# A change to a kernel

A Trainium2 kernel in raw Bass. Each change is traced through the code before it is run; then its result is given, and at the end why.

## The inputs

From the reference program:

~~~python
kernel_name = 'mk_xattn_ffn_d1_seqx_r8_1d90e1'
~~~

The reference program's inputs, by name, type and shape:

~~~text
x: float32 [4, 256, 256]
ctx_512: float32 [4, 256, 64]
mask_SxS2_bk1: bool [256, 256]
mask_BxS2_bf0: bool [4, 256]
L0_xattn_Wq: float32 [64, 64]
L0_xattn_bq: float32 [64]
L0_xattn_Wk: float32 [64, 64]
L0_xattn_bk: float32 [64]
L0_ffn_Wr: float32 [64, 256]
L0_ffn_router_bias: float32 [64]
L0_ffn_affinity: float32 [64, 4]
L0_ffn_te_W1: float32 [128, 256]
L0_ffn_te_b1: float32 [128]
L0_ffn_te_W2: float32 [4, 128]
L0_ffn_te_b2: float32 [4]
L0_ffn_Wg: float32 [64, 256, 64]
L0_ffn_Wu: float32 [64, 256, 64]
L0_ffn_Wd: float32 [64, 64, 256]
L0_ffn_Sg: float32 [2, 256, 256]
L0_ffn_Su: float32 [2, 256, 256]
L0_ffn_Sd: float32 [2, 256, 256]
~~~

## The kernel

This version passes the check below. Parts that the changes do not touch are left out, as marked.

~~~python
from contextlib import ExitStack
from dataclasses import dataclass
from typing import Any
import concourse.bass as bass
from concourse import mybir
F32 = mybir.dt.float32
F16 = mybir.dt.float16
BF16 = mybir.dt.bfloat16
I32 = mybir.dt.int32
U32 = mybir.dt.uint32
U8 = mybir.dt.uint8
ALU = mybir.AluOpType
ACT = mybir.ActivationFunctionType
AX = mybir.AxisListType
P = 128
B, S, D = 4, 256, 256
H = 64
E, F, K, ND = 64, 64, 4, 4
NSH, HSH = 2, 256
N = B * S
NT = N // P
TPB = S // P
DC = D // P
HB = P // 2
NP = E // 2
MAXG = 64
MAXOV = MAXG // 2
U = 18
SLOTS = (NP + 2 * U) * P
WE = DC * 2 * F + D // 2
STEP = N
NJ = NT * K
GJ = 2 * K
BIG = 1e30
SENTINEL = -3e38
CHOSEN = 3e38
ROUND = 12582912.0
EPS = 1e-5
XB = 6
YB = 6
NC = 8
EARLY = 2
NR = NJ // GJ
LG_BANK = (4, 6)
LEAD = NP - U
@dataclass
class Tile:
    at: Any
    uses: Any
    col: int
    slot: int
    j: int
def static_tile(q):
    return Tile(q, q // XB, q % XB, q, q - NP)
def turn_tile(turn, j):
    return Tile(turn * U + (NP + j), turn * (U // XB) + (NP + j) // XB, (NP + j) % XB, NP + j - U if j >= 0 else NP + j, j)
def build_xattn_moe(nc, x, proj, amask, kmask, router, task, b2, rbias, shared, weights, out):
    z_dram = nc.dram_tensor("z_rows", (N, D), F32, kind="Internal").ap()
    y_dram = nc.dram_tensor("y_slots", (SLOTS, D), I32, kind="Internal").ap()
    with ExitStack() as ctx:
        def sb(name, shape, dt=F32):
            return ctx.enter_context(nc.sbuf_tensor(name, shape, dt))
        def sem(name):
            return ctx.enter_context(nc.semaphore(name))
        w_sb = sb("w_sb", [P, E, WE])
        shared_sb = sb("shared_sb", [P, NSH * 2 * DC * HSH + NSH * DC * D])
        sgu_sb = shared_sb[:, 0:NSH * 2 * DC * HSH].rearrange("p (i g c h) -> p i g c h", i=NSH, g=2, c=DC)
# ... lines 68 to 82 left out
        hsh = sb("hsh", [P, NSH * DC, N])
        qc = hsh[:, 0:2, :].rearrange("p a n -> p (a n)").rearrange("p (i d) -> p i d", d=D)
        mb = hsh[:, 2:4, :].rearrange("p a (b s) -> p a b s", b=B)
        qkT = sb("qkT", [P, 2, N])
        sgu_v = qkT[:, :, :].rearrange("p a (r n) -> p a r n", r=2)
        sc = sb("sc", [P, 2, TPB, S])
        kneg = z[:, 0:B, :].rearrange("p b t -> p (b t)")
        aneg = z[:, B:B + TPB, :]
        xg = sb("xg", [P, XB, D])
        xgT = sb("xgT", [P, 2, DC, P])
        sg = sb("sg", [P, 2, F])
        hh = sb("hh", [P, 2, 2, F])
        hT = sb("hT", [P, 2, P])
        ysb = sb("ysb", [P, YB, D])
        tok_now = sb("tok_now", [P, U], U32)
        ident = sb("ident", [P, P])
        ones_bf = sb("ones_bf", [P, P], BF16)
        tri = sb("tri", [P, P], BF16)
        tri_less = sb("tri_less", [E, E], BF16)
        lanes = sb("lanes", [P, P, GJ], F16)
        expert_keys = sb("expert_keys", [P, E, GJ], F16)
        e_step = sb("e_step", [1, E], BF16)
# ... lines 105 to 154 left out
        pairs = [ctx.enter_context(nc.psum_tensor(f"pb{2 * i}", [P, 2, 512], F32)) for i in range(4)]
        pb = [pairs[i // 2][:, i % 2, :] for i in range(8)]
# ... lines 157 to 160 left out
        ld_over = [sem(f"ld_over{j}") for j in range(U)]
# ... lines 162 to 181 left out
        unit_ps, unit_sb, unit_h = sem("unit_ps"), sem("unit_sb"), sem("unit_h")
        got = [sem(f"got{n}") for n in range(XB)]
        xT_ps, xT_sb, tok_set, gu_ps, silu_ok, h_ok, hT_ps, hT_sb, y_ps, y_sb = (
            sem("xT_ps"), sem("xT_sb"), sem("tok_set"), sem("gu_ps"), sem("silu_ok"), sem("h_ok"), sem("hT_ps"),
            sem("hT_sb"), sem("y_ps"), sem("y_sb"))
        zeroed = sem("zeroed")
        y_out = [sem(f"y_out{n}") for n in range(YB // 2)]
        back = [sem(f"back{n}") for n in range(NC)]
        pick_ok, w_step = sem("pick_ok"), sem("w_step")
        down_ps, mixed, shared_in, out_ok = sem("down_ps"), sem("mixed"), sem("shared_in"), sem("out_ok")
        def x_rows(dram, b):
            return dram[b * S:(b + 1) * S, :].rearrange("(c p) d -> p c d", p=P)
        def turn_count(eng):
            eng.wait_ge(turns_step, 1)
            return eng.value_load(turns[0:1, 0:1], min_val=1, max_val=2)
        units = [(0, 0, 0), (0, 0, 1), (0, 1, 0), (1, 0, 0), (1, 1, 0), (0, 1, 1), (1, 0, 1), (1, 1, 1)]
        block = ctx.enter_context(nc.Block())
        def tiles(eng, step, lags):
            for s in range(NP):
                step(lambda lag: static_tile(s - lag) if s >= lag else None, s, None)
            n_turns = turn_count(eng)
            with eng.Fori(0, n_turns) as turn:
                for k in range(U):
                    step(lambda lag: turn_tile(turn, k - lag), k, turn)
            for k in range(lags - 1):
                step(lambda lag: turn_tile(n_turns, k - lag) if k < lag else None, None, n_turns)
            return n_turns
        @block.sync
        def _(sp):
            sp.dma_start(proj_sb[0:H, :], proj).then_inc(ld_proj, 16)
            sp.dma_start(xs[:, 0:TPB, :], x_rows(x, 0)).then_inc(ld_x[0], 16)
            sp.dma_start(kmask_sb[:, :], kmask.partition_broadcast(P)).then_inc(ld_kmask, 16)
            sp.dma_start(amask_sb[:, :, :], amask.rearrange("(c p) t -> p c t", p=P)).then_inc(ld_mask, 16)
            for b in range(1, B):
                sp.dma_start(xs[:, TPB * b:TPB * (b + 1), :], x_rows(x, b)).then_inc(ld_x[b], 16)
            sp.dma_start(router_sb[:, :], router).then_inc(ld_router, 16)
            sp.dma_start(aff_sb[:, :], task).then_inc(ld_task, 16)
            sp.dma_start(b2_sb[:, :], b2.partition_broadcast(B)).then_inc(ld_b2, 16)
            sp.dma_start(rb_sb[:, :], rbias.partition_broadcast(P)).then_inc(ld_rb, 16)
            sp.dma_start(shared_sb[:, :], shared).then_inc(ld_shared, 16)
            def load_weights(n):
                sp.dma_start(w_sb[:, 8 * n:8 * (n + 1), :],
                             weights[8 * n:8 * (n + 1), :, :].rearrange("e p n -> p e n")).then_inc(ld_w[n], 16)
            for n in range(4):
                load_weights(n)
            for b in range(B):
                sp.wait_ge(z_ok, TPB * (b + 1))
                sp.dma_start(x_rows(z_dram, b), z[:, TPB * b:TPB * (b + 1), :]).then_inc(z_out, 16)
                load_weights(4 + b)
            def experts_of(group):
                _, experts = nc.values_load_multi_w_load_instructions(
                    group_e[0:1, bass.ds(group, 4)], engines=[mybir.EngineType.SP], min_val=0, max_val=E - 1,
                    skip_runtime_bounds_check_because="VectorE has bounded the expert of every group by E - 1")
                return list(experts)
            def load_over(experts, j):
                for g, e in enumerate(experts):
                    sp.dma_start(w_sb[:, 2 * (LEAD + j) + g, :],
                                 weights[bass.ds(e, 1), :, :].rearrange("o p n -> p (o n)")).then_inc(ld_over[j], 16)
            def store_two(q):
                n = q % YB
                sp.wait_ge(y_sb, q + 2)
                sp.dma_start(y_dram[q * P:(q + 2) * P, :].rearrange("(u p) d -> p u d", p=P),
                             ysb[:, n:n + 2, :].bitcast(I32)).then_inc(y_out[n // 2], 16)
            def store_two_of(turn, k):
                n = (LEAD + k) % YB
                sp.wait_ge(y_sb, turn * U + (LEAD + k + 2))
                sp.dma_start(y_dram[bass.ds((turn * U + (LEAD + k)) * P, 2 * P), :].rearrange("(u p) d -> p u d", p=P),
                             ysb[:, n:n + 2, :].bitcast(I32)).then_inc(y_out[n // 2], 16)
            for q in range(0, LEAD, 2):
                store_two(q)
            sp.wait_ge(expert_ok, 2)
            n_turns = turn_count(sp)
            with sp.Fori(0, n_turns) as turn:
                for k in range(0, U, 2):
                    store_two_of(turn, k)
                    experts = experts_of(turn * (2 * U) + 2 * k)
                    load_over(experts[:2], k)
                    load_over(experts[2:], k + 1)
            for k in range(0, U, 2):
                store_two_of(n_turns, k)
            for i in range(NT):
                sp.wait_ge(mixed, (i + 1) * K)
                sp.wait_ge(shared_in, i + 1)
                sp.dma_start(out[i * P:(i + 1) * P, :], xs[:, i, :]).then_inc(out_ok, 16)
            sp.wait_ge(out_ok, 16 * NT)
        @block.gpsimd
        def _(pool):
            g = nc.gpsimd
            g.memset(mhalf[:, :], -0.5).then_inc(const_ok, 1)
            g.memset(warm[:, :], 0.0).then_inc(warm_ok, 1)
            g.memset(ident[:, :], 0.0).then_inc(const_ok, 1)
            g.memset(ones_bf[:, :], 1.0).then_inc(const_ok, 1)
            g.iota(lanes[:, :, :], [[1, P], [0, GJ]], base=0, channel_multiplier=0, allow_small_or_imprecise_dtypes=True).then_inc(const_ok, 1)
            g.iota(tok_no[:, :], [[P, NT]], base=-N, channel_multiplier=1, allow_small_or_imprecise_dtypes=True).then_inc(const_ok, 1)
            g.iota(e_step[:, :], [[STEP, E]], base=0, channel_multiplier=0, allow_small_or_imprecise_dtypes=True).then_inc(step_ok, 1)
            pool.wait_ge(const_ok, 3)
            g.affine_select(out=ident[:, :], in_=ident[:, :], compare_op=ALU.not_equal, fill=1.0, base=0,
                            pattern=[[-1, P]], channel_multiplier=1).then_inc(const_ok, 1)
            g.affine_select(out=tri[:, :], in_=ones_bf[:, :], compare_op=ALU.is_ge, fill=0.0, base=0,
# ... lines 281 to 285 left out
            def add_masks(b):
                if b == 0:
                    pool.wait_ge(aneg_ok, 1)
                    pool.wait_ge(mask_ok, 1)
                g.tensor_tensor(mb[:, :, b, :], aneg, kneg[:, b * S:(b + 1) * S].unsqueeze(1).broadcast_to([P, TPB, S]),
                                ALU.add).then_inc(mask_ok, 1)
# ... lines 292 to 310 left out
            for t in range(NP):
                n = t % XB
                if t >= XB:
                    pool.wait_ge(xT_ps, t - XB + 1)
                g.indirect_dma_start(xg[:, n, :], None, z_dram, bass.IndirectOffsetOnAxis(ap=tok[:, t:t + 1], axis=0),
                                     bounds_check=N - 1, oob_is_err=False).then_inc(got[n], 16)
# ... lines 317 to 330 left out
            for n in range(YB // 2):
                pool.wait_ge(y_out[n], n_turns * (16 * U // YB) + 16 * len(range(2 * n, NP, YB)))
            last_row = n_turns * (U * P) + (NP * P - 1)
            pool.wait_ge(slotf, 5)
            for j in range(NJ):
                if j >= NC:
                    pool.wait_ge(mixed, j - NC + 1)
                g.indirect_dma_start(z[:, j % NC, :].bitcast(I32), None, y_dram,
                                     bass.IndirectOffsetOnAxis(ap=slot_i[:, 0, j:j + 1].bitcast(U32), axis=0),
                                     bounds_check=last_row, oob_is_err=False).then_inc(back[j % NC], 16)
        def evac_zT(act, b):
            act.wait_ge(zT_ps, b + 1)
            for c in range(DC):
                nc.scalar.activation(zT[:, c, b * S:(b + 1) * S], pb[b][:, c * S:(c + 1) * S], ACT.Identity,
                                     accum_out=zsum[:, c, b:b + 1]).then_inc(zT_sb, 1)
        @block.scalar
        def _(act):
            a = nc.scalar
            for blk in range(2):
                if blk == 1:
                    act.wait_ge(ld_mask, 16)
                    a.activation(aneg, amask_sb[:, :, :], ACT.Identity, scale=-BIG).then_inc(aneg_ok, 1)
                act.wait_ge(proj_ps, blk + 1)
                for w in range(2):
                    a.activation(qkT[0:H, w, blk * 512:(blk + 1) * 512], pb[blk][w * H:(w + 1) * H, :], ACT.Identity,
                                 bias=proj_sb[0:H, N + 2 * H + w:N + 2 * H + w + 1]).then_inc(qk_sb, 1)
            def centre(b):
                act.wait_ge(nmr1_ok, b + 1)
                for i in range(TPB * b, TPB * (b + 1)):
                    a.activation(qc[:, i, :], xs[:, i, :], ACT.Identity, bias=nmr1[:, i:i + 1], scale=rstd1[:, i:i + 1]).then_inc(qc_ok, 1)
            def normalise(b):
                act.wait_ge(nmr2_ok, b + 1)
                for c in range(TPB):
                    i = TPB * b + c
                    a.activation(z[:, i, :], xs[:, i, :], ACT.Identity, bias=nmr2[:, i:i + 1], scale=rstd2[:, i:i + 1]).then_inc(z_ok, 1)
            centre(0)
            centre(1)
            for b in range(B):
                for c in range(TPB):
                    i = TPB * b + c
                    act.wait_ge(nmax_ok, b + 1)
                    a.activation(sc[:, b % 2, c, :], sc[:, b % 2, c, :], ACT.Exp, bias=nmax[:, i:i + 1],
                                 accum_out=ssum[:, i:i + 1]).then_inc(exp_ok, 1)
# ... lines 374 to 377 left out
                if b >= 2:
                    evac_zT(act, b - 2)
            act.wait_ge(warm_ok, 1)
            a.activation(warm[:, 1:2], warm[:, 0:1], ACT.Gelu)
            normalise(B - 1)
            evac_zT(act, B - 2)
            evac_zT(act, B - 1)
            act.wait_ge(h1_ps, 1)
            a.activation(h1[:, :], pb[5][:, 0:B], ACT.Gelu, bias=b1_sb, scale=1.0 / S).then_inc(h1_ok, 1)
            act.wait_ge(task_dve, 3)
            a.activation(tl[:, 1, :], tl[:, 0, :], ACT.Exp, bias=ts_[:, 1:2], accum_out=ts_[:, 2:3]).then_inc(task_exp, 1)
            for half in range(2):
                act.wait_ge(lb_ok, 2 + half)
                a.activation(logit[:, 4 * half:4 * half + 4, :],
                             pb[LG_BANK[half]][:, 0:4 * E].rearrange("p (i e) -> p i e", e=E), ACT.Identity).then_inc(logit_sb, 1)
            act.wait_ge(lsub_ok, 1)
            a.activation(logit[:, :, :], logit[:, :, :], ACT.Exp).then_inc(lexp_ok, 1)
            def unit(n):
                act.wait_ge(unit_ps, n + 1)
                if n >= 2:
                    act.wait_ge(unit_h, n - 1)
                bank = 2 * (n % 2)
                a.activation(sgu_v[:, 0, n % 2, :], pb[bank][:, :], ACT.Silu).then_inc(unit_sb, 1)
                if n < EARLY:
                    a.activation(sgu_v[:, 1, n % 2, :], pb[bank + 1][:, :], ACT.Identity).then_inc(unit_sb, 1)
            def value(r):
                act.wait_ge(lane_ok, r + 1)
                for c in range(GJ // K):
                    i = r * GJ // K + c
                    a.activation(lane_no[:, r, :, c * K:(c + 1) * K], oh_lane[:, r % 2, :, c * K:(c + 1) * K], ACT.Identity,
                                 scale=tok_no[:, i:i + 1]).then_inc(valued, 1)
            unit(0)
            for r in range(NR):
                value(r)
            for n in range(1, EARLY):
                unit(n)
            def step(which, s, turn):
                tile = which(3)
                if tile:
                    act.wait_ge(hT_ps, tile.at + 1)
                    a.activation(hT[:, tile.col % 2, :], pb[7][:, 0:P], ACT.Identity).then_inc(hT_sb, 1)
                tile = which(1)
                if tile:
                    n = tile.col % 2
                    act.wait_ge(gu_ps, tile.at + 1)
                    a.activation(sg[:, n, :], pb[2 + n][:, 0:F], ACT.Silu).then_inc(silu_ok, 1)
                tile = which(4)
                if tile:
                    act.wait_ge(y_ps, tile.at + 1)
                    if turn is not None or tile.at >= YB:
                        act.wait_ge(y_out[tile.col // 2], tile.uses * 16)
                    a.activation(ysb[:, tile.col, :].rearrange("p (c d) -> p c d", c=2), pairs[2][:, :, 0:P], ACT.Identity).then_inc(y_sb, 1)
            tiles(act, step, 5)
            for n in range(EARLY, len(units)):
                unit(n)
        @block.vector
        def _(dve):
            v = nc.vector
            v.memset(xg[:, :, :], 0.0).then_inc(zeroed, 1)
            v.memset(group_e[:, :], 0).then_inc(expert_ok, 1)
            v.memset(tok_over[:, MAXOV:], 0).then_inc(tok_step, 1)
            def stats(b):
                t = slice(TPB * b, TPB * (b + 1))
                dve.wait_ge(ld_x[b], 16)
                for i in range(TPB * b, TPB * (b + 1)):
                    v.bn_stats(st[:, i, :], xs[:, i, :]).then_inc(stat1, 1)
                for i in range(TPB * b, TPB * (b + 1)):
                    dve.wait_ge(stat1, i + 1)
                    v.bn_aggr(mv1[:, i, :], st[:, i, :]).then_inc(mv1_ok, 1)
                dve.wait_ge(mv1_ok, TPB * (b + 1))
                v.tensor_scalar(veps[:, 0, t], mv1[:, t, 1], EPS, None, ALU.add).then_inc(var1, 1)
            def shift1(b):
                t = slice(TPB * b, TPB * (b + 1))
                dve.wait_ge(rstd1_ok, b + 1)
                v.scalar_tensor_tensor(nmr1[:, t], mv1[:, t, 0], -1.0, rstd1[:, t], ALU.mult, ALU.mult).then_inc(nmr1_ok, 1)
# ... lines 453 to 490 left out
            def shift2(b):
                t = slice(TPB * b, TPB * (b + 1))
                dve.wait_ge(rstd2_ok, b + 1)
                v.scalar_tensor_tensor(nmr2[:, t], mv2[:, t, 0], -1.0, rstd2[:, t], ALU.mult, ALU.mult).then_inc(nmr2_ok, 1)
# ... lines 495 to 566 left out
            def one_hot_lanes(r):
                n, cols = r % 2, slice(r * GJ, (r + 1) * GJ)
                if r >= 2:
                    dve.wait_ge(valued, 2 * (r - 1))
                v.tensor_tensor(oh_lane[:, n, :, :], lanes[:, 0:HB, :],
                                slot_h[:, 0, cols].unsqueeze(1).broadcast_to([P, HB, GJ]), ALU.is_equal).then_inc(lane_ok, 1)
            def one_hot_groups(r, keys, base):
                n, cols = r % 2, slice(r * GJ, (r + 1) * GJ)
                if base + r >= 2:
                    dve.wait_ge(listed, base + r - 1)
                v.tensor_tensor(oh_group[:, n, :, :], keys,
                                slot_h[:, 1, cols].unsqueeze(1).broadcast_to([P, MAXG, GJ]), ALU.is_equal).then_inc(group_ok, 1)
            def tokens(dst, src, rounds):
                dve.wait_ge(listed, rounds)
                for g in range(2):
                    v.tensor_scalar(dst[g * HB:(g + 1) * HB, :], src[:, g::2], float(N), None, ALU.add).then_inc(tok_step, 1)
            def needs():
                dve.wait_ge(count_ps, 1)
                v.tensor_scalar(need[:, 0, :], pb[5][0:E, 0:P], float(HB), 1.0 / HB, ALU.max, ALU.mult).then_inc(need_ok, 1)
                dve.wait_ge(need_ok, 1)
                v.tensor_scalar(need[:, 1, :], need[:, 0, :], -0.5 - 0.5 / HB, ROUND, ALU.add, ALU.add).then_inc(need_ok, 1)
                dve.wait_ge(need_ok, 2)
                v.tensor_scalar(need_bf[:, :], need[:, 1, :], -ROUND, None, ALU.add).then_inc(need_ok, 1)
# ... lines 590 to 617 left out
            def turn_numbers():
                dve.wait_ge(base_ps, 2)
                v.tensor_copy(cuml[:, :], pb[5][0:E, 256:257]).then_inc(cmp_ok, 1)
                v.tensor_scalar(turns[:, :], pb[5][0:1, 260:261], float(2 * U), 1.0, ALU.is_gt, ALU.add).then_inc(turns_step, 1)
                dve.wait_ge(cmp_ok, 1)
                v.tensor_scalar(cmp[:, :], lanes[0:E, 0:MAXG, 0], cuml[:, :], None, ALU.is_ge).then_inc(cmp_ok, 1)
            def group_experts():
                dve.wait_ge(expert_ps, 1)
                dve.wait_ge(expert_ok, 1)
                v.tensor_scalar(group_e[:, 0:MAXG], pb[6][0:1, 320:320 + MAXG], float(E - 1), None, ALU.min).then_inc(expert_ok, 1)
            codes()
            for r in range(NR):
# ... lines 630 to 634 left out
            turn_numbers()
            def pick_choice(j):
                i, k = j // K, j % K
                if j >= 4:
                    dve.wait_ge(pick_ok, j - 3)
                v.scalar_tensor_tensor(junk[:, j % 4, :], slotmap[:, i, :], slot8[:, i, k:k + 1], logit[:, i, :],
                                       ALU.is_equal, ALU.mult, accum_out=pick[:, j:j + 1]).then_inc(pick_ok, 1)
            def weights_of_choices():
                dve.wait_ge(pick_ok, NJ)
                pk = pick[:, :].rearrange("p (i k) -> p i k", k=K)
                v.tensor_reduce(zden[:, 1, :], pk, AX.X, ALU.add).then_inc(w_step, 1)
                dve.wait_ge(w_step, 2)
                v.scalar_tensor_tensor(zden[:, 2, :], zden[:, 0, :], 1e-8, zden[:, 1, :], ALU.mult, ALU.add).then_inc(w_step, 1)
                dve.wait_ge(w_step, 3)
                v.reciprocal(zden[:, 0, :], zden[:, 2, :]).then_inc(w_step, 1)
                dve.wait_ge(w_step, 4)
                v.tensor_tensor(wgt[:, :].rearrange("p (i k) -> p i k", k=K), pk,
                                zden[:, 0, :].unsqueeze(2).broadcast_to([P, NT, K]), ALU.mult).then_inc(w_step, 1)
            def unit(n):
                i, hc, blk = units[n]
                dve.wait_ge(unit_sb, 2 * n + 2 if n < EARLY else EARLY + n + 1)
                u = sgu_v[:, 1, n % 2, :] if n < EARLY else pb[2 * (n % 2) + 1][:, :]
                v.tensor_tensor(hsh[:, 2 * i + hc, blk * 512:(blk + 1) * 512], sgu_v[:, 0, n % 2, :], u,
                                ALU.mult).then_inc(unit_h, 1)
            for n in range(EARLY):
                unit(n)
            def step(which, s, turn):
                tile = which(0)
                if tile:
                    n = tile.col % 2
                    dve.wait_ge(xT_ps, tile.at + 1)
                    v.tensor_copy(xgT[:, n, :, :], pb[n][:, 0:D].rearrange("p (c n) -> p c n", c=DC)).then_inc(xT_sb, 1)
                tile = which(1)
                if tile:
                    n = tile.col % 2
                    dve.wait_ge(silu_ok, tile.at + 1)
                    if turn is not None or tile.at >= 2:
                        dve.wait_ge(hT_ps, tile.at - 1)
                    v.tensor_tensor(hh[:, n, :, :], sg[:, n, :].unsqueeze(1).broadcast_to([P, 2, F]),
                                    pb[2 + n][:, F:2 * F].unsqueeze(1).broadcast_to([P, 2, F]), ALU.mult).then_inc(h_ok, 1)
                if turn is not None:
                    if s == U - 1:
                        v.tensor_copy(tok_now[:, :], tok_over[:, bass.ds(turn * U + U, U)]).then_inc(tok_set, 1)
                    return
                if s == 4:
                    group_experts()
                if s == 5:
                    dve.wait_ge(lexp_ok, 1)
                    dve.wait_ge(z_out, 16 * B)
                    v.tensor_reduce(zden[:, 0, :], logit[:, :, :], AX.X, ALU.add).then_inc(w_step, 1)
                if s in (6, 8, 10, 12):
                    one_hot_groups((s - 6) // 2, lanes[:, MAXG:2 * MAXG, :], NR)
                if s == 16:
                    tokens(tok_over[:, 0:MAXOV], pb[6][0:HB, 192:192 + MAXG], 2 * NR)
                    dve.wait_ge(tok_step, 5)
                    v.tensor_copy(tok_now[:, :], tok_over[:, 0:U]).then_inc(tok_set, 1)
                if 13 <= s < 29:
                    pick_choice(2 * (s - 13))
                    pick_choice(2 * (s - 13) + 1)
                if s == 29:
                    weights_of_choices()
            tiles(dve, step, 2)
            def add_choice(j):
                i, k = j // K, j % K
                dve.wait_ge(back[j % NC], 16 * (j // NC + 1))
                if k:
                    dve.wait_ge(mixed, j)
                if j == NJ - 1:
                    dve.wait_ge(shared_in, NT)
                v.scalar_tensor_tensor(xs[:, i, :], z[:, j % NC, :], wgt[:, j:j + 1], xs[:, i, :],
                                       ALU.mult, ALU.add).then_inc(mixed, 1)
            def add_shared(i):
                dve.wait_ge(down_ps, i + 1)
                dve.wait_ge(mixed, min(K * (i + 1), NJ - 1))
                v.tensor_tensor(xs[:, i, :], pb[4 + i % 4][:, 0:D], xs[:, i, :], ALU.add).then_inc(shared_in, 1)
# ... lines 710 to 724 left out
        def _(pe):
# ... lines 726 to 730 left out
            for b in range(B):
                pe.wait_ge(qk_sb, 2 * (b // 2 + 1))
                for c in range(TPB):
                    q0 = b * S + c * P
                    ins = t.matmul(pb[4 + b][:, c * S:(c + 1) * S], qkT[0:H, 0, q0:q0 + P], qkT[0:H, 1, b * S:(b + 1) * S],
                                   start=True, stop=True)
                ins.then_inc(score_ps, 1)
            pe.wait_ge(const_ok, 9)
            def logits(b):
                pe.wait_ge(zT_sb, DC * (b + 1))
                if b == 0:
                    pe.wait_ge(ld_router, 16)
                if b % 2 == 0:
                    pe.wait_ge(score_x, LG_BANK[b // 2] - 3)
                for c in range(TPB):
                    i = TPB * b + c
                    for h in range(DC):
                        t.matmul(pb[LG_BANK[b // 2]][:, i % 4 * E:(i % 4 + 1) * E], zT[:, h, i * P:(i + 1) * P], wr_sb[:, h, :],
                                 start=(i % 4 == 0 and h == 0), stop=False, skip_group_check=True)
            def unit(n, g, halves=(0, 1)):
                i, hc, blk = units[n]
                if n == 0 and g == 0 and 0 in halves:
                    pe.wait_ge(ld_shared, 16)
                if 2 <= n < EARLY + 2:
                    pe.wait_ge(unit_sb, 2 * (n - 1))
                elif n >= EARLY + 2:
                    pe.wait_ge(unit_h, n - 1)
                for h in halves:
                    ins = t.matmul(pb[2 * (n % 2) + g][:, :], sgu_sb[:, i, g, h, hc * P:(hc + 1) * P],
                                   zT[:, h, blk * 512:(blk + 1) * 512], start=(h == 0), stop=(h == DC - 1),
                                   skip_group_check=True)
                if g and 1 in halves:
                    ins.then_inc(unit_ps, 1)
            for b in range(B):
                pe.wait_ge(z_ok, TPB * (b + 1))
                for h in range(DC):
                    for c in range(TPB):
                        i = TPB * b + c
                        ins = t.transpose(pb[b][:, h * S + c * P:h * S + (c + 1) * P], z[:, i, h::DC], ident[:, :])
                ins.then_inc(zT_ps, 1)
                if b >= 1:
                    logits(b - 1)
            pe.wait_ge(zT_sb, DC * B)
            pe.wait_ge(score_x, B)
            for h in range(DC):
                ins = t.matmul(pb[5][:, 0:B], te1_sb[:, h, :], zsum[:, h, :], start=(h == 0), stop=(h == DC - 1))
            ins.then_inc(h1_ps, 1)
            pe.wait_ge(h1_ok, 1)
            t.matmul(pb[5][0:B, 16:16 + ND], h1[:, :], te2_sb, start=True, stop=True).then_inc(tl_ps, 1)
            logits(B - 1)
            pe.wait_ge(task_dve, 5)
            t.transpose(pb[5][0:ND, 32:32 + B], tl[:, 2, :], ident[0:B, 0:B]).then_inc(td_ps, 1)
            pe.wait_ge(tdT_ok, 1)
            pe.wait_ge(ld_task, 16)
            for b in range(B):
# ... lines 786 to 788 left out
                if b % 2:
                    ins.then_inc(logit_ps, 1)
            unit(0, 0)
            pe.wait_ge(step_ok, 1)
# ... lines 793 to 797 left out
            for i in range(NT - 1):
                ins = t.matmul(pb[7][:, (i + 1) * E:].rearrange("p (i e) -> p i e", e=E), ones_bf[:, :],
                               chosen[:, i, :].unsqueeze(1).broadcast_to([P, NT - 1 - i, E]),
                               start=False, stop=(i == NT - 2), skip_group_check=True)
            ins.then_inc(rank_ps, 1)
            pe.wait_ge(logit_sb, 2)
            for i in range(NT):
                ins = t.matmul(pb[5][0:E, 0:P], chosen[:, i, :], ones_bf[:, :], start=(i == 0), stop=(i == NT - 1))
            ins.then_inc(count_ps, 1)
            unit(0, 1)
            unit(1, 0)
            def list_tokens(r, base, col):
                pe.wait_ge(group_ok, base + r + 1)
                pe.wait_ge(valued, 2 * (r + 1))
                for j in range(GJ):
                    ins = t.matmul(pb[6][0:HB, col:col + MAXG], lane_no[:, r, :, j], oh_group[:, r % 2, :, j],
                                   start=(r == 0 and j == 0), stop=(r == NR - 1 and j == GJ - 1), skip_group_check=True)
                ins.then_inc(listed, 1)
            for r in range(NR):
                list_tokens(r, 0, 128)
            pe.wait_ge(need_ok, 3)
            pe.wait_ge(code_ok, 1)
            t.matmul(pb[7][:, :].rearrange("p (i e) -> p i e", e=E), need_bf[:, :],
                     tri_less[:, :].unsqueeze(1).broadcast_to([E, NT, E]),
                     start=False, stop=True, skip_group_check=True).then_inc(base_ps, 1)
            t.matmul(pb[5][0:E, 256:257], tri[0:E, 0:E], need_bf[:, 0:1], start=True, stop=True, skip_group_check=True)
            t.matmul(pb[5][0:1, 260:261], need_bf[:, 0:1], ones_bf[0:E, 0:1], start=True, stop=True,
                     skip_group_check=True).then_inc(base_ps, 1)
            unit(1, 1)
            pe.wait_ge(unit_sb, 2)
            def step(which, s, turn):
                tile = which(0)
                if tile:
                    pe.wait_ge(got[tile.col], (tile.uses + 1) * 16)
                    for h in range(DC):
                        ins = t.transpose(pb[tile.col % 2][:, h * P:(h + 1) * P], xg[:, tile.col, h::DC], ident[:, :])
                    ins.then_inc(xT_ps, 1)
                tile = which(3)
                if tile:
                    pe.wait_ge(h_ok, tile.at + 1)
                    if turn is not None or tile.at >= 1:
                        pe.wait_ge(hT_sb, tile.at)
                    t.transpose(pb[7][:, 0:P], hh[:, tile.col % 2, :, :].rearrange("p a f -> p (a f)"), ident[:, :]).then_inc(hT_ps, 1)
                tile = which(1)
                if tile:
                    n = tile.col % 2
                    pe.wait_ge(xT_sb, tile.at + 1)
                    if turn is None:
                        if tile.at == 0:
                            pe.wait_ge(unit_sb, 2 * EARLY)
                        if tile.at % 4 == 0:
                            pe.wait_ge(ld_w[tile.at // 4], 16)
                    elif tile.j >= 0:
                        pe.wait_ge(ld_over[tile.j], turn * 32 + 32)
                    for c in range(DC):
                        for g in range(2):
                            h = slice(g * HB, (g + 1) * HB)
                            ins = t.matmul(pb[2 + n][h, 0:2 * F], xgT[:, n, c, h],
                                           w_sb[:, 2 * tile.slot + g, c * 2 * F:(c + 1) * 2 * F],
                                           start=(c == 0), stop=(c == DC - 1))
                    ins.then_inc(gu_ps, 1)
                tile = which(4)
                if tile:
                    n = tile.col % 2
                    if turn is None:
                        pe.wait_ge(hT_sb, tile.at + 1)
                        if tile.at >= 1:
                            pe.wait_ge(y_sb, tile.at)
                    else:
                        pe.wait_ge(y_sb, y_no)
                        pe.reg_add(y_no, y_no, 1)
                        if not which(3):
                            pe.wait_ge(hT_sb, tile.at + 1)
                            t.transpose(pb[6][:, 0:P], ident[:, :], ident[:, :])
                    for c in range(2):
                        f = slice(c * F, (c + 1) * F)
                        for g in range(2):
                            h = slice(g * HB, (g + 1) * HB)
                            ins = t.matmul(pb[4 + c][h, 0:P], hT[f, n, h], w_sb[f, 2 * tile.slot + g, DC * 2 * F:],
                                           start=True, stop=True)
                    ins.then_inc(y_ps, 1)
                if turn is not None:
                    return
                if s == 2:
                    pe.wait_ge(cmp_ok, 2)
                    t.matmul(pb[6][0:1, 320:320 + MAXG], ones_bf[0:E, 0:1], cmp[:, :], start=True, stop=True,
                             skip_group_check=True).then_inc(expert_ps, 1)
                if s in (7, 9, 11, 13):
                    list_tokens((s - 7) // 2, NR, 192)
            y_no = ctx.enter_context(pe.register("y_no"))
            pe.reg_mov(y_no, LEAD + U - 4)
            n_turns = tiles(pe, step, 5)
            pe.wait_ge(xT_sb, n_turns * U + NP)
            pe.wait_ge(h_ok, n_turns * U + NP)
            pe.wait_ge(y_sb, n_turns * U + NP)
            def shared_out(i):
                if i >= 4:
                    pe.wait_ge(shared_in, i - 3)
                for q in range(NSH * DC):
                    ins = t.matmul(pb[4 + i % 4][:, 0:D], hsh[:, q, i * P:(i + 1) * P], sd_sb[:, q, :],
                                   start=(q == 0), stop=(q == NSH * DC - 1))
                ins.then_inc(down_ps, 1)
            for blk in range(2):
                for n in range(*((EARLY, 5), (5, len(units)))[blk]):
# ... lines 902 to 906 left out
def kernel(x, ctx_512, mask_SxS2_bk1, mask_BxS2_bf0, L0_xattn_Wq, L0_xattn_bq, L0_xattn_Wk, L0_xattn_bk,
# ... lines 908 to 912 left out
    def by_feature(w):
        return w.reshape(P, DC, -1)
    sgu = np.stack([np.stack([by_feature(L0_ffn_Sg[i]), by_feature(L0_ffn_Su[i])], 1) for i in range(NSH)], 1)
    sd = L0_ffn_Sd.reshape(NSH * DC, P, D).transpose(1, 0, 2)
# ... lines 917 to 934 left out
    aps = {k: nc.dram_tensor(f"in_{k}", v.shape, mybir.dt.from_np(v.dtype), kind="ExternalInput").ap() for k, v in arrays.items()}
    out = nc.dram_tensor("out", (N, D), F32, kind="ExternalOutput").ap()
# ... lines 937 to 940 left out
~~~

## The check

Each version is built for the chip and then run in the instruction-level simulator with its race detector on. The run must end, and the outputs must be finite and agree with the reference within bounds. A version can fail by a data race, a semaphore race, a deadlock, NaN or inf, wrong values, a read of memory that it has not written, or a refusal by the build. The simulator fills memory that was never written with NaN and refuses most reads of bytes that still belong to an earlier tile.

## Change 1, to the kernel above

~~~diff
--- before.py
+++ after.py
@@ -42,7 +42,9 @@
 EARLY = 2
 NR = NJ // GJ
 LG_BANK = (4, 6)
-LEAD = NP - U
+SLOT0 = 6
+def over_slot(j):
+    return SLOT0 + j if j < U - 4 else NP - U + j
 @dataclass
 class Tile:
     at: Any
@@ -53,7 +55,11 @@
 def static_tile(q):
     return Tile(q, q // XB, q % XB, q, q - NP)
 def turn_tile(turn, j):
-    return Tile(turn * U + (NP + j), turn * (U // XB) + (NP + j) // XB, (NP + j) % XB, NP + j - U if j >= 0 else NP + j, j)
+    return Tile(turn * U + (NP + j), turn * (U // XB) + (NP + j) // XB, (NP + j) % XB, over_slot(j) if j >= 0 else NP + j, j)
+def static_pair(p):
+    return static_tile(2 * p), static_tile(2 * p + 1)
+def turn_pair(turn, k):
+    return turn_tile(turn, 2 * k), turn_tile(turn, 2 * k + 1)
 def build_xattn_moe(nc, x, proj, amask, kmask, router, task, b2, rbias, shared, weights, out):
     z_dram = nc.dram_tensor("z_rows", (N, D), F32, kind="Internal").ap()
     y_dram = nc.dram_tensor("y_slots", (SLOTS, D), I32, kind="Internal").ap()
@@ -89,7 +95,7 @@
         kneg = z[:, 0:B, :].rearrange("p b t -> p (b t)")
         aneg = z[:, B:B + TPB, :]
         xg = sb("xg", [P, XB, D])
-        xgT = sb("xgT", [P, 2, DC, P])
+        xgT = sb("xgT", [P, XB, DC, P])
         sg = sb("sg", [P, 2, F])
         hh = sb("hh", [P, 2, 2, F])
         hT = sb("hT", [P, 2, P])
@@ -196,15 +202,15 @@
             return eng.value_load(turns[0:1, 0:1], min_val=1, max_val=2)
         units = [(0, 0, 0), (0, 0, 1), (0, 1, 0), (1, 0, 0), (1, 1, 0), (0, 1, 1), (1, 0, 1), (1, 1, 1)]
         block = ctx.enter_context(nc.Block())
-        def tiles(eng, step, lags):
-            for s in range(NP):
-                step(lambda lag: static_tile(s - lag) if s >= lag else None, s, None)
+        def rounds(eng, step, lags):
+            for p in range(NP // 2):
+                step(lambda lag: static_pair(p - lag) if p >= lag else (), p, None)
             n_turns = turn_count(eng)
             with eng.Fori(0, n_turns) as turn:
-                for k in range(U):
-                    step(lambda lag: turn_tile(turn, k - lag), k, turn)
+                for k in range(U // 2):
+                    step(lambda lag: turn_pair(turn, k - lag), k, turn)
             for k in range(lags - 1):
-                step(lambda lag: turn_tile(n_turns, k - lag) if k < lag else None, None, n_turns)
+                step(lambda lag: turn_pair(n_turns, k - lag) if k < lag else (), None, n_turns)
             return n_turns
         @block.sync
         def _(sp):
@@ -233,32 +239,19 @@
                     group_e[0:1, bass.ds(group, 4)], engines=[mybir.EngineType.SP], min_val=0, max_val=E - 1,
                     skip_runtime_bounds_check_because="VectorE has bounded the expert of every group by E - 1")
                 return list(experts)
-            def load_over(experts, j):
+            def load_over(turn, experts, j):
+                first, after = over_slot(0) + 1 + j * 7 // 4, NP + j + 1
+                sp.wait_ge(y_ps, turn * (after - first) + first)
                 for g, e in enumerate(experts):
-                    sp.dma_start(w_sb[:, 2 * (LEAD + j) + g, :],
+                    sp.dma_start(w_sb[:, 2 * over_slot(j) + g, :],
                                  weights[bass.ds(e, 1), :, :].rearrange("o p n -> p (o n)")).then_inc(ld_over[j], 16)
-            def store_two(q):
-                n = q % YB
-                sp.wait_ge(y_sb, q + 2)
-                sp.dma_start(y_dram[q * P:(q + 2) * P, :].rearrange("(u p) d -> p u d", p=P),
-                             ysb[:, n:n + 2, :].bitcast(I32)).then_inc(y_out[n // 2], 16)
-            def store_two_of(turn, k):
-                n = (LEAD + k) % YB
-                sp.wait_ge(y_sb, turn * U + (LEAD + k + 2))
-                sp.dma_start(y_dram[bass.ds((turn * U + (LEAD + k)) * P, 2 * P), :].rearrange("(u p) d -> p u d", p=P),
-                             ysb[:, n:n + 2, :].bitcast(I32)).then_inc(y_out[n // 2], 16)
-            for q in range(0, LEAD, 2):
-                store_two(q)
             sp.wait_ge(expert_ok, 2)
             n_turns = turn_count(sp)
             with sp.Fori(0, n_turns) as turn:
                 for k in range(0, U, 2):
-                    store_two_of(turn, k)
                     experts = experts_of(turn * (2 * U) + 2 * k)
-                    load_over(experts[:2], k)
-                    load_over(experts[2:], k + 1)
-            for k in range(0, U, 2):
-                store_two_of(n_turns, k)
+                    load_over(turn, experts[:2], k)
+                    load_over(turn, experts[2:], k + 1)
             for i in range(NT):
                 sp.wait_ge(mixed, (i + 1) * K)
                 sp.wait_ge(shared_in, i + 1)
@@ -411,23 +404,30 @@
                 value(r)
             for n in range(1, EARLY):
                 unit(n)
-            def step(which, s, turn):
-                tile = which(3)
-                if tile:
-                    act.wait_ge(hT_ps, tile.at + 1)
-                    a.activation(hT[:, tile.col % 2, :], pb[7][:, 0:P], ACT.Identity).then_inc(hT_sb, 1)
-                tile = which(1)
-                if tile:
+            def step(which, p, turn):
+                if which(2):
+                    first = which(2)[0]
+                    act.wait_ge(hT_ps, first.at + 2)
+                    a.activation(hT[:, :, :], pb[7][:, 0:2 * P].rearrange("p (n l) -> p n l", n=2), ACT.Identity).then_inc(hT_sb, 2)
+                for tile in which(1):
                     n = tile.col % 2
                     act.wait_ge(gu_ps, tile.at + 1)
                     a.activation(sg[:, n, :], pb[2 + n][:, 0:F], ACT.Silu).then_inc(silu_ok, 1)
-                tile = which(4)
-                if tile:
+                for tile in which(2):
+                    n = tile.col % 2
                     act.wait_ge(y_ps, tile.at + 1)
-                    if turn is not None or tile.at >= YB:
+                    if n == 0 and (turn is not None or tile.at >= YB):
                         act.wait_ge(y_out[tile.col // 2], tile.uses * 16)
-                    a.activation(ysb[:, tile.col, :].rearrange("p (c d) -> p c d", c=2), pairs[2][:, :, 0:P], ACT.Identity).then_inc(y_sb, 1)
-            tiles(act, step, 5)
+                    a.activation(ysb[:, tile.col, :].rearrange("p (c d) -> p c d", c=2), pairs[2][:, :, n * P:(n + 1) * P],
+                                 ACT.Identity).then_inc(y_sb, 1)
+                if which(2):
+                    first = which(2)[0]
+                    rows = (y_dram[first.at * P:(first.at + 2) * P, :] if turn is None else
+                            y_dram[bass.ds(turn * (U * P) + (NP + first.j) * P, 2 * P), :])
+                    act.wait_ge(y_sb, first.at + 2)
+                    act.dma_start(rows.rearrange("(u p) d -> p u d", p=P),
+                                  ysb[:, first.col:first.col + 2, :].bitcast(I32)).then_inc(y_out[first.col // 2], 16)
+            rounds(act, step, 3)
             for n in range(EARLY, len(units)):
                 unit(n)
         @block.vector
@@ -658,42 +658,37 @@
                                 ALU.mult).then_inc(unit_h, 1)
             for n in range(EARLY):
                 unit(n)
-            def step(which, s, turn):
-                tile = which(0)
-                if tile:
-                    n = tile.col % 2
+            def step(which, p, turn):
+                for tile in which(0):
                     dve.wait_ge(xT_ps, tile.at + 1)
-                    v.tensor_copy(xgT[:, n, :, :], pb[n][:, 0:D].rearrange("p (c n) -> p c n", c=DC)).then_inc(xT_sb, 1)
-                tile = which(1)
-                if tile:
+                    v.tensor_copy(xgT[:, tile.col, :, :],
+                                  pb[tile.col % 2][:, 0:D].rearrange("p (c n) -> p c n", c=DC)).then_inc(xT_sb, 1)
+                for tile in which(1):
                     n = tile.col % 2
                     dve.wait_ge(silu_ok, tile.at + 1)
-                    if turn is not None or tile.at >= 2:
-                        dve.wait_ge(hT_ps, tile.at - 1)
                     v.tensor_tensor(hh[:, n, :, :], sg[:, n, :].unsqueeze(1).broadcast_to([P, 2, F]),
                                     pb[2 + n][:, F:2 * F].unsqueeze(1).broadcast_to([P, 2, F]), ALU.mult).then_inc(h_ok, 1)
                 if turn is not None:
-                    if s == U - 1:
+                    if p == U // 2 - 1:
                         v.tensor_copy(tok_now[:, :], tok_over[:, bass.ds(turn * U + U, U)]).then_inc(tok_set, 1)
                     return
-                if s == 4:
+                if p == 2:
                     group_experts()
-                if s == 5:
                     dve.wait_ge(lexp_ok, 1)
                     dve.wait_ge(z_out, 16 * B)
                     v.tensor_reduce(zden[:, 0, :], logit[:, :, :], AX.X, ALU.add).then_inc(w_step, 1)
-                if s in (6, 8, 10, 12):
-                    one_hot_groups((s - 6) // 2, lanes[:, MAXG:2 * MAXG, :], NR)
-                if s == 16:
+                if 3 <= p < 7:
+                    one_hot_groups(p - 3, lanes[:, MAXG:2 * MAXG, :], NR)
+                if p == 8:
                     tokens(tok_over[:, 0:MAXOV], pb[6][0:HB, 192:192 + MAXG], 2 * NR)
                     dve.wait_ge(tok_step, 5)
                     v.tensor_copy(tok_now[:, :], tok_over[:, 0:U]).then_inc(tok_set, 1)
-                if 13 <= s < 29:
-                    pick_choice(2 * (s - 13))
-                    pick_choice(2 * (s - 13) + 1)
-                if s == 29:
+                if 7 <= p < 15:
+                    for j in range(4 * (p - 7), 4 * (p - 6)):
+                        pick_choice(j)
+                if p == 15:
                     weights_of_choices()
-            tiles(dve, step, 2)
+            rounds(dve, step, 2)
             def add_choice(j):
                 i, k = j // K, j % K
                 dve.wait_ge(back[j % NC], 16 * (j // NC + 1))
@@ -825,21 +820,21 @@
                      skip_group_check=True).then_inc(base_ps, 1)
             unit(1, 1)
             pe.wait_ge(unit_sb, 2)
-            def step(which, s, turn):
-                tile = which(0)
-                if tile:
+            def step(which, p, turn):
+                for tile in which(0):
                     pe.wait_ge(got[tile.col], (tile.uses + 1) * 16)
                     for h in range(DC):
+                        if h == 0 and tile.col % 2 == 0 and (turn is not None or p):
+                            pe.wait_ge(xT_sb, tile.at)
+                        if h == 1 and turn is not None:
+                            pe.wait_ge(ld_over[tile.j], turn * 32 + 32)
                         ins = t.transpose(pb[tile.col % 2][:, h * P:(h + 1) * P], xg[:, tile.col, h::DC], ident[:, :])
                     ins.then_inc(xT_ps, 1)
-                tile = which(3)
-                if tile:
+                for tile in which(2):
+                    n = tile.col % 2
                     pe.wait_ge(h_ok, tile.at + 1)
-                    if turn is not None or tile.at >= 1:
-                        pe.wait_ge(hT_sb, tile.at)
-                    t.transpose(pb[7][:, 0:P], hh[:, tile.col % 2, :, :].rearrange("p a f -> p (a f)"), ident[:, :]).then_inc(hT_ps, 1)
-                tile = which(1)
-                if tile:
+                    t.transpose(pb[7][:, n * P:(n + 1) * P], hh[:, n, :, :].rearrange("p a f -> p (a f)"), ident[:, :]).then_inc(hT_ps, 1)
+                for tile in which(1):
                     n = tile.col % 2
                     pe.wait_ge(xT_sb, tile.at + 1)
                     if turn is None:
@@ -847,46 +842,42 @@
                             pe.wait_ge(unit_sb, 2 * EARLY)
                         if tile.at % 4 == 0:
                             pe.wait_ge(ld_w[tile.at // 4], 16)
-                    elif tile.j >= 0:
-                        pe.wait_ge(ld_over[tile.j], turn * 32 + 32)
                     for c in range(DC):
                         for g in range(2):
                             h = slice(g * HB, (g + 1) * HB)
-                            ins = t.matmul(pb[2 + n][h, 0:2 * F], xgT[:, n, c, h],
+                            ins = t.matmul(pb[2 + n][h, 0:2 * F], xgT[:, tile.col, c, h],
                                            w_sb[:, 2 * tile.slot + g, c * 2 * F:(c + 1) * 2 * F],
                                            start=(c == 0), stop=(c == DC - 1))
                     ins.then_inc(gu_ps, 1)
-                tile = which(4)
-                if tile:
+                if which(2):
+                    if turn is None:
+                        pe.wait_ge(hT_sb, which(2)[0].at + 2)
+                    elif which(1):
+                        pe.wait_ge(hT_sb, hT_no)
+                        pe.reg_add(hT_no, hT_no, 2)
+                    else:
+                        pe.wait_ge(hT_sb, hT_no)
+                        t.transpose(pb[6][:, 0:P], ident[:, :], ident[:, :])
+                for tile in which(2):
                     n = tile.col % 2
-                    if turn is None:
-                        pe.wait_ge(hT_sb, tile.at + 1)
-                        if tile.at >= 1:
-                            pe.wait_ge(y_sb, tile.at)
-                    else:
-                        pe.wait_ge(y_sb, y_no)
-                        pe.reg_add(y_no, y_no, 1)
-                        if not which(3):
-                            pe.wait_ge(hT_sb, tile.at + 1)
-                            t.transpose(pb[6][:, 0:P], ident[:, :], ident[:, :])
                     for c in range(2):
                         f = slice(c * F, (c + 1) * F)
                         for g in range(2):
                             h = slice(g * HB, (g + 1) * HB)
-                            ins = t.matmul(pb[4 + c][h, 0:P], hT[f, n, h], w_sb[f, 2 * tile.slot + g, DC * 2 * F:],
+                            ins = t.matmul(pb[4 + c][h, n * P:(n + 1) * P], hT[f, n, h], w_sb[f, 2 * tile.slot + g, DC * 2 * F:],
                                            start=True, stop=True)
                     ins.then_inc(y_ps, 1)
                 if turn is not None:
                     return
-                if s == 2:
+                if p == 1:
                     pe.wait_ge(cmp_ok, 2)
                     t.matmul(pb[6][0:1, 320:320 + MAXG], ones_bf[0:E, 0:1], cmp[:, :], start=True, stop=True,
                              skip_group_check=True).then_inc(expert_ps, 1)
-                if s in (7, 9, 11, 13):
-                    list_tokens((s - 7) // 2, NR, 192)
-            y_no = ctx.enter_context(pe.register("y_no"))
-            pe.reg_mov(y_no, LEAD + U - 4)
-            n_turns = tiles(pe, step, 5)
+                if 4 <= p < 8:
+                    list_tokens(p - 4, NR, 192)
+            hT_no = ctx.enter_context(pe.register("hT_no"))
+            pe.reg_mov(hT_no, NP - 2)
+            n_turns = rounds(pe, step, 3)
             pe.wait_ge(xT_sb, n_turns * U + NP)
             pe.wait_ge(h_ok, n_turns * U + NP)
             pe.wait_ge(y_sb, n_turns * U + NP)
~~~

### Trace

1. Hunks in order.
- `LEAD` goes; `SLOT0 = 6` and `over_slot(j)` place overflow weights in `w_sb`. `turn_tile` uses it.
- `static_pair`/`turn_pair` give two tiles per step. `xgT` grows from 2 to 6 buffers.
- `tiles` becomes `rounds`: 16 static steps, 9 per turn, `lags - 1` drain steps.
- SP: `load_over` waits on `y_ps`; the y stores leave SP.
- ACT: one evacuation of `pb[7]` per pair (`hT_sb` +2), y evacuation by column half of `pairs[2]` (banks 4, 5), and the y stores with `y_out`.
- DVE: `xgT[col]`, no `hT_ps` wait before `hh`, side work moved to pair steps.
- PE: an `xT_sb` wait, `ld_over` moved to the transpose, `pb[7]` by halves, y by halves of banks 4 and 5, register `hT_no` for `y_no`.

2. Overflow slots. `over_slot` gives 6..19 for j = 0..13 and 28..31 for j = 14..17. Carried tiles j = -4..-1 use slot 32+j = 28..31: the last static tiles on turn 0, and j = 14..17 of the previous turn later. Both agree.

3. Can a load overwrite weights still in use? Turn 0 waits `y_ps >= 7 + j*7//4`. j=0 needs 7 (tile 6 finished) and gets 7; j=13 needs 20 and gets 29; j=14 needs 29 and gets 31; j=17 needs 32 and gets 36. Turn 1 waits `33 + j`, so turn 0's tile j is finished. Closed by `sp.wait_ge(y_ps, ...)`.

4. Can those waits deadlock? After 16 static steps `y_ps` is 28. Turn 0 raises it to 30 at k=0, 32 at k=1, 34 at k=2, 36 at k=3. PE needs `ld_over[12]` and `[13]` at k=6 (28, 29), and `[16]`, `[17]` at k=8 (35, 36), after those counts. In turn 1, j=17 waits 50, reached at k=1 and needed at k=8. issues no y stores that others need before this. No cycle. `ld_over[j]` rises 32 per turn and PE waits for 32, then 64; the second load is behind `y_ps`, so increments of two turns do not mix.

5. `xT`. PE writes `pb[0]`/`pb[1]`, and the even tile waits `xT_sb >= tile.at`, covering both earlier copies; p=0 is covered by `pe.wait_ge(unit_sb, 2)`. DVE writes `xgT[col]`, last read by the gate matmuls of tile at-6, which is pair p-3, issued in PE step p-2, before the transposes whose `xT_ps` DVE awaits. The TensorE page of the Trainium skill states that matmuls start and complete in program order. Closed.

6. `hh` without the `hT_ps` wait. Before writing pair q, DVE waits `silu_ok`, which follows `gu_ps` of pair q. In PE step q+1 the transposes of pair q-1 precede the gate matmuls of pair q. So the old `hh` has been read. For `pb[2+n]`, PE's `h_ok` wait for pair q-1 precedes the gate matmuls of pair q; tile 0 waits `unit_sb >= 4`. Closed.

7. `pb[7]` and `hT`. ACT waits `hT_ps >= first.at + 2`, so both transposes have ended before it reads the bank. PE waits `hT_sb` of that pair before its y matmuls, and so before the next step's transposes. `hT` is rewritten only after transposes that follow the old y matmuls. Register: 30 at turn 0 k=0 (tiles 28, 29), +2 per step, 48 at turn 1 k=0 (46, 47). In the drain k=0 has `which(1)` and adds 2; k=1 takes the `else` with the next value. Counts match. An increment of 2 on an ACT instruction is new; the Trainium skill's overview gives compute semaphores an increment of 1, without saying that 2 is refused. A small risk of refusal remains.

8. y stores. ACT waits `y_sb >= first.at + 2` before its DMA. The buffer wait is `uses * 16` on the even tile, which covers the odd one since one store moves both. Static stores per semaphore are 6, 5, 5, matching the pool's `len(range(2 * n, NP, YB))`; a turn adds 3 each. Rows at `turn*2304 + (32+j)*128` match the tile number. Closed.

9. y PSUM inside a pair. PE runs `for tile in which(2):` with output `pb[4 + c][h, n * P:(n + 1) * P]`. After tile n=0's four matmuls, `ins.then_inc(y_ps, 1)` fires and tile n=1's four matmuls follow with no wait between. They write columns 128..255 of banks 4 and 5, all four quadrants across the two `h`.
ACT takes tile n=0 at `act.wait_ge(y_ps, tile.at + 1)` and reads `pairs[2][:, :, 0:P]`: columns 0..127 of banks 4 and 5, all partitions.
Is the read ordered with the second tile's writes? With p=2, pair 0: `y_ps` becomes 1, ACT may start; PE goes on to tile 1 towards `y_ps` = 2. ACT waits only for 1. PE waits nothing: the former `pe.wait_ge(y_sb, tile.at)` and `pe.wait_ge(y_sb, y_no)` went with the removed block, and `pe.wait_ge(hT_sb, which(2)[0].at + 2)` stands once, ahead of both tiles. The `y_out` wait on ACT is absent here because `tile.at < YB`, and would order nothing with PE.

10. Do disjoint columns close it? The PSUM page of the Trainium skill says that two engines on the same bank and 32-partition quadrant at once collide whatever the columns, and asks for guarding by bank rather than address. Here the same banks and quadrants are touched by a PE write and an ACT read that nothing orders. The bytes differ, the bank does not. Suspicion stands.

11. Across pairs in the same banks: pair q waits `hT_sb` of pair q, incremented by ACT after its `y_sb >= first.at + 2` wait for pair q-1. That order is sound, so the hazard is only within a pair, but in every pair.

12. Side work. The expert matmul comes at PE p=1 and `group_experts` at DVE p=2. `one_hot_groups` runs at p=3..6 and `list_tokens` at PE p=4..7; round 2 at p=5 needs `listed >= 5`, given by PE p=4. `tokens` at p=8 needs 8, given at p=7. `pick_choice` covers 4 x 8 = 32 choices. `tok_now` is rewritten at turn step 8 after both last `xT_ps` waits. The drain's dummy transpose into `pb[6]` comes long after `tokens`. `xgT` adds 4 KiB per partition; a total cannot be formed with allocations left out. Lines 317 to 330 of the pool are left out and unchanged.

13. Weighing. Slots, counts and buffers close. One fault is left: ACT's read of y tile 0 in banks 4 and 5 against PE's unordered write of y tile 1 to the same banks, from the first pair onwards. The detector should meet it at static step p=2. The doubt is whether disjoint columns of one bank are reported, and the stated check includes PSUM bank conflicts. The forecast is a data race.

Verdict before the run: it fails with a data race (chance of passing: 19 in 100).

### Result

The version failed with a data race.

~~~text
PsumBankConflict: PSUM bank conflict (core 0): Activation READ(pb4) and the earlier PE WRITE(pb4) both use PSUM bank 4, partitions 0-31, and nothing orders them: the earlier instruction is PE instruction #146 and engine Activation is only synchronized with PE instructions through #145.
Prior Instruction I-2451 :  PE Matmult out=[dt.float32@pb4_set+128:[[1024, 64], [1, 128]]] in=[dt.float32@w_sb_set+1024:[[24576, 64], [1, 128]], dt.float32@hT_set+128:[[256, 64], [1, 64]]] start_tensor_calc=True stop_tensor_calc=True tile_size=(64, 64) tile_position=(0, 0) 
Current Instruction I-969 : ACT Activation wait:S[y_ps]>=1 out=[dt.float32@ysb_set:[[1536, 128], [1, 256]]] in=[dt.float32@pb4_set:[[1024, 128], [512, 2], [1, 128]], 0, 1, 0] func=ActivationFunctionType.Identity  update:S[y_sb]++1
~~~

## Trying a fix

Step 9 of the trace found this fault. ACT instruction I-969 waits `S[y_ps]>=1`, which covers PE only through #145, while I-2451, PE #146, writes `pb4` from column 128 for tile 1. A repair can make the even tile's read wait for both tiles of its pair, at `act.wait_ge(y_ps, tile.at + 1)`.

~~~diff
--- before.py
+++ after.py
@@ -416,5 +416,5 @@
                 for tile in which(2):
                     n = tile.col % 2
-                    act.wait_ge(y_ps, tile.at + 1)
+                    act.wait_ge(y_ps, tile.at + (2 - n))
                     if n == 0 and (turn is not None or tile.at >= YB):
                         act.wait_ge(y_out[tile.col // 2], tile.uses * 16)
~~~

Both evacuations now wait for `first.at + 2`, after all eight matmuls into banks 4 and 5. The next pair's matmuls still wait for `hT_sb`, raised after `y_sb` of this pair. PE needs nothing from ACT between its two y tiles, so no deadlock arises. No space is added. The remaining risk is a fault hidden by this early stop, in the turns, the `hT_sb` increment of 2 or the left-out pool lines; a pass is likely. Chance of passing: 82 in 100.

The patched version passed the check.

The passing run confirms that the even tile's wait, `tile.at + (2 - n)`, orders both reads of a pair after its last write to the banks; the patched version was not run on a chip. It cures the fault. It gives up the overlap of tile 0's evacuation with tile 1's matmuls. A PE wait on `y_sb` between the two tiles would be another place to mend.

## Why change 1 failed

The deciding rule is from the Trainium skill's PSUM page: two engines in one bank and 32-partition quadrant at once collide even at disjoint columns. Before the change, `pe.wait_ge(y_sb, tile.at)`, and in turns `pe.wait_ge(y_sb, y_no)`, held each tile's matmuls until the previous evacuation. By that page an overlap on a chip raises `PSUM_COLLISION` and can corrupt the read; not run.

The trace in hindsight. One clause is false: step 13 says that the stated check includes PSUM bank conflicts, but the text under "The check" lists data races and does not name bank conflicts. Steps 9 and 10 decided the case and hold. The result settles step 13's doubt, since the checker does report disjoint columns of one bank. The passing run settles step 7's doubt: the build took the `hT_sb` increment of 2, which the patched version keeps. The space total that step 12 could not form did not stop the build. The patched version still relies on step 11's ordering between pairs, and passed with it.

To carry over. When a change packs two tiles' outputs into column halves of one PSUM bank and drops the per-tile wait, check that every read of the bank by another engine is still ordered with every write to the same 32-partition quadrants of it, whatever the columns. A wait in the reader or a wait in the writer can give that order.
